# A change to a kernel

A Trainium2 kernel in raw Bass. Each change is traced through the code before it is run; then its result is given, and at the end why.

## The inputs

From the reference program:

~~~python
kernel_name = 'mk_prb_d1_jaxref_r8_17d34e'
~~~

The reference program's inputs, by name, type and shape:

~~~text
L0_attn_hidden_states: float32 [1, 1024, 256]
L0_attn_Wq: float32 [256, 256]
L0_attn_Wk: float32 [256, 256]
L0_attn_Wv: float32 [256, 256]
L0_attn_Wo: float32 [256, 256]
L0_attn_splat_positions: float32 [16, 8, 16]
L0_attn_splat_directions: float32 [16, 8, 16]
L0_attn_splat_log_scales: float32 [16, 8]
L0_attn_splat_log_amplitudes: float32 [16, 8]
L0_attn_directional_strength: float32 []
L0_attn_position_sensitivity: float32 []
L0_attn_gsa_strength: float32 []
L0_ffn_input_ids: int32 [4, 128]
L0_ffn_gate_w: float32 [16, 256]
L0_ffn_gate_b: float32 [16]
L0_ffn_W1: float32 [16, 176, 256]
L0_ffn_W3: float32 [16, 176, 256]
L0_ffn_W2: float32 [16, 256, 176]
L0_ffn_Ws1: float32 [176, 256]
L0_ffn_Ws3: float32 [176, 256]
L0_ffn_Ws2: float32 [256, 176]
~~~

## The kernel

This version passes the check below. Parts that the changes do not touch are left out, as marked.

~~~python
from contextlib import ExitStack
import concourse.bass as bass
from concourse import mybir
def bass_splat_attention_moe_layer(nc, x, wqkvo, params, w13, w2, ws13, ws2, out):
    f32, bf16, u32 = mybir.dt.float32, mybir.dt.bfloat16, mybir.dt.uint32
    ALU, ACT, AX = mybir.AluOpType, mybir.ActivationFunctionType, mybir.AxisListType
    T, D = x.shape
    P = 128
    NT = T // P
    KD = D // P
    H, NS, HD = 16, 8, 16
    E, I, CAP = 16, 176, 128
    I2 = I // 2
    CH = 512
    NC = T // CH
    TC = CH // P
    GH = 2
    NG = H // GH
    GW = GH * HD
    SPL = 3
    WB, XB, YB = 3, 2, 2
    QB = 3
    RUNS = [(0, 0, 3), (48, 1, 2), (80, 2, 1)]
    KR = HD * 6
    KS = KR + 2
    NEG = -1.0e30
    EPS = 1e-5
    SAFE = 40.0
    SCALE = HD ** -0.5
    xn_d = nc.dram_tensor("xn_scratch", (T, D), f32).ap()
    ye_d = nc.dram_tensor("ye_scratch", (E * CAP, D), f32).ap()
    gap_d = nc.dram_tensor("gap_scratch", (NG, 2, GH, T), bf16).ap()
    ctx = ExitStack()
    with ctx:
        def sb(name, shape, dt):
            return ctx.enter_context(nc.sbuf_tensor(name, shape, dt))
        def sem(name):
            return ctx.enter_context(nc.semaphore(name))
# ... lines 39 to 41 left out
        xnT = xx[:, 1, :].rearrange("p (k t) -> p k t", k=KD)
# ... lines 43 to 59 left out
        feat = [arena_o[:, 0:2, :], rest_[:, :, :]]
# ... lines 61 to 72 left out
        pv_sb = sb("pv_sb", [P, CH], f32)
# ... lines 74 to 80 left out
        ident = sb("ident", [P, P], f32)
# ... lines 82 to 91 left out
        NPRM = 2 * (2 * HD + 2)
# ... lines 93 to 95 left out
        PS, DS, GG = (prm[:, NPRM + n:NPRM + n + 1] for n in range(3))
        gw_sb = prm[:, NPRM + 3:NPRM + 3 + KD * E].rearrange("p (k e) -> p k e", k=KD)
        gb_sb = prm[:, NPRM + 3 + KD * E:].rearrange("p (o e) -> p o e", o=1)
        par = sb("par", [P, 15, 2], f32)
        (IS2, AMP, NSQ, NRM, RN, PD, PP, HI2, BG, BD, C1, C2, AC, BND, TMP) = [par[:, n, :] for n in range(15)]
        one = sb("one", [P, 5], f32)
# ... lines 102 to 114 left out
        g_ = [g_flat[:, n * P:(n + 1) * P].rearrange("p (n e) -> p n e", e=E) for n in range(11)] + [g_last[:, :, :]]
# ... lines 116 to 123 left out
        ps = ctx.enter_context(nc.psum_tensor("ps", [P, 8, CH], f32))
        psb = ps[:, :, :].rearrange("p b n -> p (b n)").bitcast(bf16).rearrange("p (b n) -> p b n", b=8)
        par_in, wqk_in, wvo_in, ws_in = (sem(n) for n in ("par_in", "wqk_in", "wvo_in", "ws_in"))
        consts, ones_set, ones_in = sem("consts"), sem("ones_set"), sem("ones_in")
# ... lines 128 to 132 left out
        first_part, squares, features = sem("first_part"), sem("squares"), sem("features")
        part_done = [sem(f"part_done{n}") for n in range(8)]
        pro_full = sem("pro_full")
        xn_out, ids_ready = sem("xn_out"), sem("ids_ready")
        qk_in = [sem(f"qk_in{n}") for n in range(QB)]
        f_in = [sem(f"f_in{n}") for n in range(2)]
        aux_full, aux_free, half_free = sem("aux_full"), sem("aux_free"), sem("half_free")
        std_ready, std_exp, gsa_ready, gsa_exp = sem("std_ready"), sem("std_exp"), sem("gsa_ready"), sem("gsa_exp")
        acc_full, acc_free = sem("acc_full"), sem("acc_free")
        last_full, last_out = sem("last_full"), sem("last_out")
        o_ready = sem("o_ready")
        shift_in = [sem(f"shift_in{n}") for n in range(NC)]
        mhl_ready = sem("mhl_ready")
        xe_in = [sem(f"xe_in{n}") for n in range(XB)]
        w_in = [sem(f"w_in{n}") for n in range(WB)]
        th_ready = sem("th_ready")
        ye_out = [sem(f"ye_out{n}") for n in range(YB)]
        gath_in = [sem(f"gath_in{n}") for n in range(NT)]
        y_out = sem("y_out")
        ident_ready, block_ready = sem("ident_ready"), sem("block_ready")
        second_rest, second_part = sem("second_rest"), sem("second_part")
        zeros_out, wide_ready = sem("zeros_out"), sem("wide_ready")
        own_in, own_plain, own_plain_read, own_full, own_read = (
            sem(n) for n in ("own_in", "own_plain", "own_plain_read", "own_full", "own_read"))
        own_step, gaps_ready = sem("own_step"), sem("gaps_ready")
        own_split, own_turned, own_rows, own_out = (sem(n) for n in ("own_split", "own_turned", "own_rows", "own_out"))
        block = ctx.enter_context(nc.Block())
        PRO = [("xnT", (0, 0)), ("xnT", (1, 0)), ("proj", (0, 0)), ("xnT", (0, 1)), ("xnT", (1, 1)),
               ("proj", (1, 0)), ("proj", (0, 1)), ("proj", (1, 1))]
        PRO += [("par", m) for m in range(2)]
        PRO += [("feat", (tc, w)) for tc in range(NC) for w in range(2)] + [("gate", 0)] + [("v", n) for n in range(NT // 2)]
        PRO += [("proj1", (s, tc)) for s in range(2) for tc in range(NC)]
        EMPTIES = {"xnT": "act", "par": "dve", "gate": "dve", "proj": "act", "feat": "act", "v": "v", "proj1": "act"}
        PB = 5
        pro_act, pro_dve = sem("pro_act"), sem("pro_dve")
        emptied = []
        for n, (kind, _) in enumerate(PRO):
            who = EMPTIES[kind]
            emptied.append(({"act": pro_act, "dve": pro_dve, "v": v_done}[who], 1 + sum(EMPTIES[k] == who for k, _ in PRO[:n])))
        N_ACT = sum(EMPTIES[k] == "act" for k, _ in PRO)
        N_DVE = sum(EMPTIES[k] == "dve" for k, _ in PRO)
        def emptied_at(task):
            return emptied[PRO.index(task)][1]
        def x_of(at):
            m, n = divmod(at, 4)
            return qk_half[m][:, n, :] if n < 2 else feat[m][:, n - 2, :]
        def part_of(at, part):
            m, n = divmod(at, 4)
            return split[:, n, part, m, :] if n < 2 else split[:, 2 + m, part, n - 2, :]
        def factor(at):
            return C1[:, at // 4:at // 4 + 1] if at % 4 == 2 else 1.0
        def rest_of_x(at):
            return rest_[:, at, :] if at < 2 else x_of(at)
        PAIRS = [(ic, 2 * p) for ic in range(NC) for p in range((ic + 1) * TC // 2)]
        NP = len(PAIRS)
        NU = 2 * NP
        NSLOT = 4 * NP
        max0 = [("max2", (h,)) for h in range(GH)] + [("max", (h, it, 0)) for h in range(GH) for it in range(2, TC)]
        max1 = [("max", (h, it, pc)) for h in range(GH) for it in range(TC, NT) for pc in range(2)]
        EARLY = 1
        def slotted(*lists):
            slots = [[] for _ in range(NSLOT)]
            for entries in lists:
                for at, t in entries:
                    slots[at].append(t)
            return slots
        ROUTE = 8
        CUM, IDS = 4, 7
        def spread_late(tasks, first, last):
            late_slots = [n for n in range(first, last + 1) if n % 4]
            return [(late_slots[len(late_slots) * n // len(tasks)], t) for n, t in enumerate(tasks)]
        def spread(tasks, first, last):
            return [(first + (last + 1 - first) * n // len(tasks), t) for n, t in enumerate(tasks)]
        def chain(steps, count, at, period):
            return [(at + period * (n // 2) + slot, (kind, n)) for n in range(count) for kind, slot in steps[n % 2]]
        SHARED = ((("sgu", 2), ("shT", 5), ("sy", 6)), (("sgu", 7), ("shT", 9), ("sy", 10)))
        EXPERT = ((("xT", 0), ("gu", 2), ("hT", 5), ("y", 6)), (("xT", 5), ("gu", 7), ("hT", 9), ("y", 10)))
        maxima = spread_late(max0, 0, 6) + [(9, ("shift", 0))] + spread_late(max1, 7, 20) + [(22, ("shift", 1))]
        LATER = 8
        first_rest = [(n // 2, ("pre", t)) for n, t in enumerate(max1[LATER:])] + [(4, ("pre", ("shift", 1)))]
        first_maxima = spread_late(max0, 5, 9) + [(12, ("shift", 0))] + spread_late(max1, 10, 20) + [(22, ("shift", 1))]
        HALF = [(2, ("square", 0)), (3, ("square", 1)),
# ... lines 215 to 218 left out
        LAST_FEAT = ("feat1", (1, 0))
        S_ROUTE, S_SHARED, S_EXPERT, S_ADD = (8, 31), (32, 148), 56, 156
        OWN_AT = (0, 3)
# ... lines 222 to 227 left out
        AT = {t: at for at, t in long}
        PLAN = []
# ... lines 230 to 243 left out
        END = [("rowsh", 0), ("oTh", 1), ("out", (TC, 1)), ("rowsh", 1), ("out", (TC + 2, 1))]
        PRE0 = max0 + [("shift", 0)]
        PRE1 = max1[0:LATER]
        AB = 3
        OWN_E = next(e for e in range(E) if AT["xT", e] >= OWN_AT[1] * NSLOT)
        UNBANKED = ("add", "route", "weights", "square", "p0", "p1", "rest", "third", "product")
# ... lines 250 to 257 left out
        DONE_BY = [sum(gg <= g for gg, _ in sequence) for g in range(NG)]
        BY_ACT = ("feat1", "hT", "shT")
# ... lines 260 to 263 left out
        TANH = [t for _, t in sequence if t[0] in ("gu", "sgu")]
        TURNED = [t for _, t in sequence if t[0] in ("hT", "shT")]
        DOWN = [t for _, t in sequence if t[0] in ("y", "sy")]
        def place(g, task):
            n = order_of[g, task]
            return 5 + n % AB, n + 1, freed[n][1]
        def full_of(task):
            return place(AT[task] // NSLOT, task)[1]
        def free_of(task):
            return place(AT[task] // NSLOT, task)[2]
        def shape_of(ic, jb):
            off = max(0, jb * P - ic * CH)
            return off, jb // TC == ic
        ROWS_QK = [(n, 2 * n + (1 - 2 * n) * step, h) for step in range(3) for n in range(2) for h in range(GH)]
        ROWS_F = [(n, 2 * n + (1 - 2 * n) * step, h, w) for step in range(3) for n in range(2) for h in range(GH)
                  for w in ((0, 1) if n == 0 and step < 2 else (None,))]
        N_QK, N_F = len(ROWS_QK), len(ROWS_F) + 1
        def load_qk_row(eng, g, b, j, done):
            n, run, h = ROWS_QK[j]
            row, part, num = RUNS[run]
            head = g * GH + h
            m, p0 = head * HD // P, head * HD % P
            src = split[p0:p0 + HD, 0, part:part + 1, m, :].to_broadcast((HD, num, T)) if n == 0 else split[p0:p0 + HD, 1, 0:num, m, :]
            eng.dma_start(stage[n][row:row + num * HD, b, h, :], src).then_inc(done, 16)
# ... lines 288 to 302 left out
        def shift_rows(eng, g, ic, to):
            eng.wait_ge(aux_free, place(g, ("shift", ic))[2])
            for h in range(GH):
                eng.dma_start(qs[KR:KS, to % QB, h, ic * CH:(ic + 1) * CH],
                              mT[h * 2 * TC:(h + 1) * 2 * TC, ic, :]).then_inc(shift_in[ic], 16)
        def wait_parts(eng, at, step):
            if step == 2:
                eng.wait_ge(part_done[at], 1)
            else:
                eng.wait_ge((first_part, second_part)[step], at + 1)
        @block.gpsimd
        def _(pool):
            steps = [0]
            def link(ins):
                steps[0] += 1
                ins.then_inc(pool_step, 1)
                pool.wait_ge(pool_step, steps[0])
            def select(t, op, fill, base, pattern, mult):
                return nc.gpsimd.affine_select(out=t, in_=t, compare_op=op, fill=fill, base=base,
                                               pattern=pattern, channel_multiplier=mult)
            link(nc.gpsimd.memset(ident[:, :], 0.0))
            select(ident[:, :], ALU.not_equal, 1.0, 0, [[-1, P]], 1).then_inc(ident_ready, 1)
            pool.wait_ge(ident_ready, 1)
            link(nc.gpsimd.memset(blockm[:, :, :], 1.0))
            for half in range(2):
                rows = blockm[64 * half:64 * half + 64, :, :]
                link(select(rows, ALU.is_ge, 0.0, 0, [[-NS, 8], [0, HD]], 1))
                ins = select(rows, ALU.is_ge, 0.0, NS - 1, [[NS, 8], [0, HD]], -1)
                ins.then_inc(block_ready, 1)
                pool.wait_ge(block_ready, half + 1)
            nc.gpsimd.memset(ones_b[:, :], 1.0).then_inc(ones_set, 1)
            pool.wait_ge(ones_set, 1)
            nc.gpsimd.memset(fq[KR:KS, 0, :, :], 0.0).then_inc(ones_set, 1)
            pool.wait_ge(ones_set, 2)
            nc.gpsimd.memset(ident_b[:, :], 0.0)
            nc.gpsimd.memset(mask_t[:, :], 0.0)
            nc.gpsimd.memset(mask_r[:, :], 0.0)
            link(nc.gpsimd.memset(upper[:, :], 1.0))
            select(ident_b[:, :], ALU.not_equal, 1.0, 0, [[-1, P]], 1)
            select(mask_t[:, :], ALU.is_ge, NEG, 0, [[1, P]], -1)
            select(mask_n, ALU.is_ge, NEG, 0, [[-1, P]], 1)
            link(select(upper[:, :], ALU.is_gt, 0.0, 0, [[1, P]], -1))
            pool.wait_ge(xn_ready, NT)
            nc.gpsimd.memset(v_full[:, :, :, HD:], 1.0)
            def count(t, pattern, mult, base=0):
                return nc.gpsimd.iota(t, pattern, base=base, channel_multiplier=mult, allow_small_or_imprecise_dtypes=True)
            count(tok[:, 0, :], [[0, NT]], 1)
            count(tok[:, 1, :], [[1, NT]], 0)
            count(iota_c[:, :], [[1, CAP]], 0)
            count(iota_r[:, :, :], [[0, NT], [-1, E]], 0, base=E)
            count(iota_s[:, :, :], [[0, NT], [CAP, E]], 0).then_inc(consts, 1)
            pool.wait_ge(wide_ready, 1)
            needed = pool.value_load(wide[0:1, 0:1], min_val=0, max_val=1)
            def own_rows_of(half, b, fb):
                pool.wait_ge(zeros_out, 16)
                pool.wait_ge(ones_in, 32)
                for at in range(4 * half, 4 * half + 4):
                    pool.wait_ge(part_done[at], 1)
                for g in range(half * NG // 2, (half + 1) * NG // 2):
                    pool.wait_ge(own_turned, g + 1)
                    pool.nop(nofuse=True)
                    for j in range(N_QK):
                        load_qk_row(pool, g, b, j, own_in)
                    for j in range(N_F - 1):
                        load_feature_row(pool, g, fb, j, own_in)
                    pool.wait_ge(own_rows, g + 1)
                    pool.nop(nofuse=True)
                    pool.dma_start(gap_d[g:g + 1, :, :, :].rearrange("o s h (i t) -> (o s h i) t", t=P),
                                   own_T[:, :]).then_inc(own_out, 16)
                    pool.wait_ge(own_out, (g + 1) * 16)
                    pool.nop(nofuse=True)
            with pool.If(needed > 0):
                own_rows_of(0, QB - 1, 1)
            pool.nop(nofuse=True).then_inc(gaps_ready, 1)
            def gather(e):
                nc.gpsimd.indirect_dma_start(
                    out=xe[:, e % XB, :], out_offset=None, in_=xn_d[:, :],
                    in_offset=bass.IndirectOffsetOnAxis(ap=ids_sb[:, e:e + 1], axis=0)).then_inc(xe_in[e % XB], 16)
            pool.wait_ge(ids_ready, 1)
            pool.wait_ge(xn_out, 16)
            pool.wait_ge(pro_full, len(PRO))
            for e in range(E):
                if e == OWN_E:
# ... lines 386 to 403 left out
        def _(sp):
# ... lines 405 to 434 left out
            def expert_in(e):
                up, down = (w13[e, :, :], w2[e, :, :]) if e < E else (ws13, ws2)
                sp.dma_start(w13_sb[:, e % WB, :, :], up.rearrange("(k p) i -> p k i", p=P)).then_inc(w_in[e % WB], 16)
                sp.dma_start(w2_sb[:, e % WB, :, :], down.rearrange("(k p) d -> p k d", p=I2)).then_inc(w_in[e % WB], 16)
            for g in range(NG):
                for at, tasks in enumerate(PLAN[g]):
# ... lines 441 to 463 left out
                    if g + 1 < NG:
                        if at == 0 and g + 1 == NG // 2:
                            for n in (6, 7):
                                sp.wait_ge(part_done[n], 1)
                        for j in range(2 * at, min(2 * at + 2, N_F)):
                            load_feature_row(sp, g + 1, (g + 1) % 2, j, f_in[(g + 1) % 2])
                    if g + 2 < NG and 0 <= at - 10 < N_QK:
                        if at == 10 and g + 2 == NG // 2:
                            for n in (4, 5):
                                sp.wait_ge(part_done[n], 1)
                        load_qk_row(sp, g + 2, (g + 2) % QB, at - 10, qk_in[(g + 2) % QB])
            for g, n in ((NG - 1, 0), (NG - 1, 2), (NG, TC), (NG, TC + 2)):
# ... lines 476 to 479 left out
        def _(act):
            A = nc.scalar.activation
            act.dma_start(prm[:, :], params).then_inc(par_in, 16)
            def root_of(c):
                act.wait_ge(var_ready, c + 1)
                A(vstd[:, 1, c * TC:(c + 1) * TC], vstd[:, 0, c * TC:(c + 1) * TC], ACT.Sqrt).then_inc(var_root, 1)
            def exponentials():
                act.wait_ge(par_in, 16)
                A(IS2, LS, ACT.Exp, scale=-2.0)
                A(AMP, LA, ACT.Exp)
                A(EG_, GG, ACT.Exp, scale=-1.0).then_inc(par_exp, 1)
            def from_proj(m, s, tc, b):
                cols = slice(tc * CH, (tc + 1) * CH)
                if (m, s, tc) == (1, 0, 0):
                    act.wait_ge(xn_out, 16)
                A(qk_half[m][:, s, cols], b, ACT.Copy).then_inc(pro_act, 1)
            def from_feat(m, tc, w, b, done):
                A(feat[m][:, w, tc * CH:(tc + 1) * CH], b, ACT.Exp if w == 0 else ACT.Tanh,
                  bias=(BG if w == 0 else BD)[:, m:m + 1]).then_inc(done, 1)
            def evacuate(task):
                kind, a = task
                n = PRO.index(task)
                act.wait_ge(pro_full, n + 1)
                b = ps[:, n % PB, :]
                if kind == "xnT":
                    k, tq = a
                    A(xnT[:, k, tq * CH:(tq + 1) * CH], b, ACT.Copy).then_inc(pro_act, 1)
                elif kind == "proj":
                    from_proj(0, *a, b)
# ... lines 509 to 515 left out
            def part0(at):
                m, n = divmod(at, 4)
                if n == 3:
                    act.wait_ge(features, m + 1)
                elif n < 2:
                    act.wait_ge(pro_act, emptied_at((("proj", "proj1")[m], (n, 1))))
                elif m == 0:
                    act.wait_ge(pro_act, emptied_at(("feat", (1, 0))))
                else:
                    act.wait_ge(half_free, free_of(("feat1", (1, 0))))
                A(part_of(at, 0), x_of(at), ACT.Copy, scale=factor(at)).then_inc(first_part, 1)
            def part1(at):
                act.wait_ge(second_rest, at + 1)
                A(part_of(at, 1), rest_of_x(at), ACT.Copy).then_inc(second_part, 1)
            root_of(0)
            act.wait_ge(norm_ready, 1)
            A(NRM, NSQ, ACT.Sqrt).then_inc(norm_root, 1)
            evacuate(("xnT", (0, 0)))
# ... lines 534 to 555 left out
            evacuate(("v", 1))
            act.wait_ge(gate_dve, 1)
            A(g_[2][:, :, :], g_[1][:, :, :], ACT.Exp, scale=-1.0).then_inc(gate_act, 1)
            evacuate(("v", 2))
            act.wait_ge(gate_dve, 2)
            A(g_[4][:, :, :], g_[3][:, :, :], ACT.Ln).then_inc(gate_act, 1)
            evacuate(("v", 3))
            evacuate(("proj1", (0, 0)))
            shift_rows(act, -1, 0, 0)
            evacuate(("proj1", (0, 1)))
            act.wait_ge(gate_dve, 3)
            A(g_[10][:, :, :], g_[11][:, :, :], ACT.Sqrt).then_inc(gate_act, 1)
            A(PRE_, GG, ACT.Exp)
            evacuate(("proj1", (1, 0)))
            evacuate(("proj1", (1, 1)))
            for at in range(4):
                act.wait_ge(part_done[at], 1)
            for g in range(NG):
                for p, (ic, jb) in enumerate(PAIRS):
                    for turn in range(4):
                        var, s = divmod(turn, 2)
                        ready, done = (std_ready, std_exp) if var == 0 else (gsa_ready, gsa_exp)
                        off, _ = shape_of(ic, jb + s)
                        act.wait_ge(ready, g * NU + (2 * p + s + 1))
                        to = probs0[:, p % 2, s, :, off:CH] if var == 0 else probs1[:, s, :, off:CH]
                        A(to, ps[:, 1 + 2 * s:3 + 2 * s, off:CH], ACT.Exp, scale=SCALE).then_inc(done, 1)
                        for kind, a in PLAN[g][4 * p + turn]:
                            if kind in ("gu", "sgu"):
                                bank, count, _ = place(g, (kind, a))
                                act.wait_ge(aux_full, count)
                                A(th, ps[:, bank, 0:I], ACT.Tanh, scale=0.5).then_inc(th_ready, 1)
                            elif kind in ("hT", "shT"):
                                bank, count, _ = place(g, (kind, a))
                                act.wait_ge(aux_full, count)
                                n = TURNED.index((kind, a))
                                if n:
                                    act.wait_ge(aux_full, full_of(DOWN[n - 1]))
                                A(hT, ps[0:I2, bank, 0:2 * P].rearrange("p (k c) -> p k c", k=2), ACT.Copy).then_inc(half_free, 1)
                            elif kind == "square":
                                act.wait_ge(pro_act, emptied_at(("proj1", (a, 1))))
                                A(sq[1][:, a, :], qk_half[1][:, a, :], ACT.Square).then_inc(squares, 1)
                            elif kind == "feat1":
                                bank, count, _ = place(g, (kind, a))
                                act.wait_ge(aux_full, count)
                                from_feat(1, *a, ps[:, bank, :], half_free)
                            elif kind == "p0":
                                part0(a)
                            elif kind == "p1":
                                part1(a)
        @block.tensor
        def _(pe):
            M = nc.tensor.matmul
            pe.wait_ge(ident_ready, 1)
            def proj(m, s, tc, b):
                for k in range(KD):
                    last = M(b, wt[:, s, k, m * P:(m + 1) * P], xnT[:, k, tc * CH:(tc + 1) * CH],
                             start=k == 0, stop=k == KD - 1)
                return last
            def features_of(m, tc, w, b):
                cols = slice(tc * CH, (tc + 1) * CH)
                steps = ((1, qk_half[m]), (0, sq[m])) if w == 0 else ((2, qk_half[m]),)
                for n, (row, src) in enumerate(steps):
                    for s in range(2):
                        side = slice(64 * s, 64 * s + 64)
                        last = M(b[side, :], gT[:, m, row, side], src[:, s, cols], start=n == 0, stop=n == len(steps) - 1)
                return last
            def prologue(n):
                kind, a = PRO[n]
                if n >= PB:
                    pe.wait_ge(*emptied[n - PB])
                b = ps[:, n % PB, :]
                if kind == "xnT":
                    k, tq = a
                    for i in range(TC):
                        t = tq * TC + i
                        pe.wait_ge(xn_ready, t + 1)
                        last = nc.tensor.transpose(b[:, i * P:(i + 1) * P], xn[:, t, k * P:(k + 1) * P], ident[:, :])
                elif kind == "par":
                    pe.wait_ge(gw_ready, 1)
                    for w in range(3):
                        nc.tensor.transpose(b[:, w * P:(w + 1) * P], gwide[:, a, w, :], ident[:, :])
                    last = nc.tensor.transpose(b[0:1, 3 * P:4 * P], BND[:, a:a + 1], ident[:, :])
                elif kind == "gate":
                    pe.wait_ge(par_in, 16)
                    pe.wait_ge(pro_act, emptied_at(("xnT", (KD - 1, NC - 1))))
                    for t in range(NT):
                        for k in range(KD):
                            last = M(b[:, t * E:(t + 1) * E], xnT[:, k, t * P:(t + 1) * P], gw_sb[:, k, :],
                                     start=k == 0, stop=k == KD - 1)
                elif kind in ("proj", "proj1"):
                    pe.wait_ge(wqk_in, 32)
                    pe.wait_ge(pro_act, emptied_at(("xnT", (KD - 1, a[1]))))
                    last = proj(0 if kind == "proj" else 1, *a, b)
                elif kind == "feat":
                    pe.wait_ge(pro_dve, 1)
                    pe.wait_ge(squares, 4)
                    pe.wait_ge(pro_act, emptied_at(("proj", (1, 1))))
                    last = features_of(0, *a, b)
                else:
                    pe.wait_ge(wvo_in, 32)
                    for i in range(2):
                        for k in range(KD):
                            last = M(b[:, i * D:(i + 1) * D], xnT[:, k, (2 * a + i) * P:(2 * a + i + 1) * P],
                                     wt[:, 2, k, :], start=k == 0, stop=k == KD - 1)
                last.then_inc(pro_full, 1)
            def weights_of(kind, a):
                return a % WB if kind in ("gu", "y") else WB - 1 if a < NT // 2 else E % WB
            def aux(g, t, pr):
                kind, a = t
                if kind in UNBANKED and t not in (("route", CUM), ("route", IDS)):
                    return
                bank, count, _ = place(g, t)
                b = ps[:, bank, :]
                if count > AB:
                    pe.wait_ge(*freed[count - 1 - AB])
# ... lines 671 to 677 left out
                elif kind == "max":
                    h, it, pc = a
                    n0, n1 = pc * CH, min((it + 1) * P, (pc + 1) * CH)
                    masked = g <= EARLY and n1 == (it + 1) * P
                    ins = M(b[:, 0:n1 - n0], qs[0:KR, pr, h, it * P:(it + 1) * P], ks[0:KR, pr, h, n0:n1], start=True, stop=not masked)
                    if masked:
                        ins = M(b[:, n1 - n0 - P:n1 - n0], ident_b[:, :], mask_n, start=False, stop=True)
                elif kind == "shift":
                    pe.wait_ge(mhl_ready, (g + 1) * NC + (a + 1))
                    ins = nc.tensor.transpose(psb[0:2 * GH * TC, bank, 0:P],
                                              mhl[:, a, :, :, :].rearrange("p h s c -> p (h s c)"), ident_b[:, :])
# ... lines 689 to 701 left out
                elif kind == "feat1":
                    if a[1] == 0:
                        pe.wait_ge(squares, 6)
                    pe.wait_ge(pro_act, emptied_at(("proj1", (1, 1))))
                    ins = features_of(1, *a, b)
                elif kind == "xT":
# ... lines 708 to 731 left out
                elif kind == "oT":
                    pe.wait_ge(acc_free, g * NC if a == 1 else g * NC + 1)
                    for i in range(TC):
                        ins = nc.tensor.transpose(b[:, i * P:(i + 1) * P], pv_sb[:, i * P:(i + 1) * P], ident[:, :])
# ... lines 736 to 739 left out
                elif kind == "rowsh":
                    pe.wait_ge(o_ready, (NG - 1) * NC + 1 + (a + 1))
                    for i in range(2):
                        ins = nc.tensor.transpose(b[:, i * P:(i + 1) * P], o_nat[:, TC + 2 * a + i, P:2 * P], ident[:, :])
                elif kind == "rows":
                    k, tq = a
                    pe.wait_ge(o_ready, NG // 2 * NC if k == 0 else (NG - 1) * NC + tq + 1)
                    for i in range(TC):
                        ins = nc.tensor.transpose(b[:, i * P:(i + 1) * P], o_nat[:, tq * TC + i, k * P:(k + 1) * P], ident[:, :])
                else:
# ... lines 750 to 752 left out
                    for kk in halves:
# ... lines 754 to 756 left out
                        else:
                            pe.wait_ge(aux_free, place(NG // 2 if kk == 0 else NG - 1, ("rows", (kk, tq)))[2])
                    for i in range(2):
                        for kk in halves:
# ... lines 761 to 779 left out
            def splat(g, p, s):
                ic, jb = PAIRS[p]
                pr = g % 2
                off, _ = shape_of(ic, jb + s)
                pe.wait_ge(std_exp, g * NU + (2 * p + s + 1))
                for h in range(GH):
                    ins = M(ps[:, 1 + 2 * s + h, off:CH], fk[:, pr, h, (jb + s) * P:(jb + s + 1) * P],
                            fq[:, pr, h, ic * CH + off:(ic + 1) * CH], start=False, stop=True,
                            skip_group_check=True)
                ins.then_inc(gsa_ready, 1)
            def pv(g, p):
                ic, jb = PAIRS[p]
                if jb == 0 and g * NC + ic > 0:
                    pe.wait_ge(acc_free, g * NC + ic)
                for s in range(2):
                    off, _ = shape_of(ic, jb + s)
# ... lines 796 to 808 left out
            def own(half, b, fb):
                with pe.Fori(half * NG // 2, (half + 1) * NG // 2) as g:
                    pe.wait_ge(own_in, (g + 1) * (16 * (N_QK + N_F - 1)))
                    for n in range(GH * NT):
                        h, it = divmod(n, NT)
                        cols = [(pc, pc * CH, min((it + 1) * P, (pc + 1) * CH)) for pc in range(it // TC + 1)]
                        pe.wait_ge(own_read, g * (GH * NT) + (n + 1))
                        for pc, n0, n1 in cols:
                            diag = n1 == (it + 1) * P
                            ins = M(ps[:, 5 + pc, 0:n1 - n0], qs[0:KR, b, h, it * P:(it + 1) * P], ks[0:KR, b, h, n0:n1],
                                    start=True, stop=not diag)
                            if diag:
                                ins = M(ps[:, 5 + pc, n1 - n0 - P:n1 - n0], ident_b[:, :], mask_n, start=False, stop=True)
                        ins.then_inc(own_plain, 1)
                        pe.wait_ge(own_plain_read, g * (GH * NT) + (n + 1))
                        for pc, n0, n1 in cols:
                            ins = M(ps[:, 5 + pc, 0:n1 - n0], fq[0:KR, fb, h, it * P:(it + 1) * P], fk[0:KR, fb, h, n0:n1],
                                    start=False, stop=True, skip_group_check=True)
                        ins.then_inc(own_full, 1)
                    pe.wait_ge(own_split, g + 1)
                    nc.tensor.transpose(psb[0:2 * GH * NT, 7, 0:P], own_hl[:, :, :, :].rearrange("p s h n -> p (s h n)"),
                                        ident_b[:, :]).then_inc(own_turned, 1)
                    pe.wait_ge(own_rows, g + 1)
# ... lines 832 to 846 left out
            for n, t in enumerate(PRE1):
                aux(-1, t, 0)
                if n % 2 and n_p + 1 + n // 2 < len(PRO):
                    prologue(n_p + 1 + n // 2)
            pe.wait_ge(pro_dve, N_DVE)
            pe.wait_ge(pro_act, N_ACT)
            pe.wait_ge(v_done, NT // 2)
# ... lines 854 to 859 left out
                    def slot(n):
                        for t in PLAN[g][4 * p + n]:
                            if t[0] == "pre":
                                aux(-1, t[1], 0)
                                continue
                            if t[0] in ("max", "max2"):
                                pe.wait_ge(qk_in[(g + 1) % QB], ((g + 1) // QB + 1) * (16 * N_QK))
                            aux(g, t, (g + 1) % QB)
# ... lines 868 to 896 left out
        def _(dve):
            V = nc.vector
            steps = [0]
            def link(ins):
                steps[0] += 1
                ins.then_inc(dve_step, 1)
                dve.wait_ge(dve_step, steps[0])
            def tt(out, a, b, op):
                return V.tensor_tensor(out, a, b, op)
            def rest_of(at):
                dve.wait_ge(first_part, at + 1)
                if at in (4, 5):
                    dve.wait_ge(half_free, free_of(LAST_FEAT))
                V.scalar_tensor_tensor(out=rest_of_x(at), in0=x_of(at), scalar=factor(at),
                                       in1=part_of(at, 0), op0=ALU.mult, op1=ALU.subtract).then_inc(second_rest, 1)
            def third_of(at):
                dve.wait_ge(second_rest, at + 1)
                dve.wait_ge(second_part, at + 1)
                tt(part_of(at, 2), rest_of_x(at), part_of(at, 1), ALU.subtract).then_inc(part_done[at], 1)
            def moments(c):
                for t in range(c * TC, (c + 1) * TC):
                    dve.wait_ge(x_in[t // 2], 16)
                    ins = V.bn_stats(stats[:, t, :], acc[:, t, :])
                link(ins)
            def variance(c):
                for t in range(c * TC, (c + 1) * TC):
                    ins = V.bn_aggr(mv[:, t, :], stats[:, t, :])
                link(ins)
                V.tensor_scalar(vstd[:, 0, c * TC:(c + 1) * TC], mv[:, c * TC:(c + 1) * TC, 1], EPS, None, ALU.add).then_inc(var_ready, 1)
            def normalise(c):
                dve.wait_ge(var_root, c + 1)
                link(V.reciprocal(vstd[:, 0, c * TC:(c + 1) * TC], vstd[:, 1, c * TC:(c + 1) * TC]))
                for t in range(c * TC, (c + 1) * TC):
                    V.tensor_scalar(xn[:, t, :], acc[:, t, :], mv[:, t, 0:1], vstd[:, 0, t:t + 1],
                                    ALU.subtract, ALU.mult).then_inc(xn_ready, 1)
            def square(s, tc):
                cols = slice(tc * CH, (tc + 1) * CH)
                dve.wait_ge(pro_act, emptied_at(("proj", (s, tc))))
                tt(sq[0][:, s, cols], qk_half[0][:, s, cols], qk_half[0][:, s, cols], ALU.mult).then_inc(squares, 1)
            moments(0)
# ... lines 937 to 946 left out
            def over_dims(col):
                return col.unsqueeze(2).to_broadcast((P, 2, HD))
# ... lines 949 to 971 left out
            link(V.tensor_scalar(blendw[:, 2:3], B_, 0.15, 0.03, ALU.mult, ALU.min))
            V.scalar_tensor_tensor(out=BND, in0=AC, scalar=AD, in1=AC, op0=ALU.mult, op1=ALU.add)
            link(V.reduce_sum(PD, tmp16[:, 0, :, :], AX.X))
            V.tensor_scalar(blendw[:, 3:4], blendw[:, 2:3], 1.0, None, ALU.mult)
            V.tensor_scalar(blendw[:, 0:1], blendw[:, 2:3], -1.0, 1.0, ALU.mult, ALU.add)
            V.tensor_scalar(blendw[:, 1:2], blendw[:, 2:3], -1.0, 1.0, ALU.mult, ALU.add)
            V.tensor_scalar(BD, PD, -1.0, None, ALU.mult).then_inc(gw_ready, 1)
            G = [g[:, :, :] for g in g_]
            R = [r_[:, n, :] for n in range(16)]
            def row(r):
                return r.unsqueeze(2).to_broadcast((P, NT, E))
            for s, tc in ((0, 0), (1, 0), (0, 1)):
                square(s, tc)
            rest_of(0)
            square(1, 1)
            for m in range(2):
                n = PRO.index(("par", m))
                dve.wait_ge(pro_full, n + 1)
                V.reduce_sum(bound[:, m * NS:(m + 1) * NS], ps[0:1, n % PB, 3 * P:3 * P + 64].rearrange("p (h n) -> p h n", n=NS), AX.X)
                V.tensor_copy(gT[:, m, :, :], ps[:, n % PB, 0:3 * P].rearrange("p (w c) -> p w c", w=3)).then_inc(pro_dve, 1)
            dve.wait_ge(pro_dve, 2)
            link(V.reduce_max(bound[:, H:H + 1], bound[:, 0:H], AX.X))
            V.tensor_scalar(wide[:, :], bound[:, H:H + 1], SAFE / SCALE, None, ALU.is_gt).then_inc(wide_ready, 1)
            def gate():
                n = PRO.index(("gate", 0))
                dve.wait_ge(pro_full, n + 1)
                V.tensor_copy(G[0], ps[:, n % PB, 0:NT * E].rearrange("p (n e) -> p n e", e=E)).then_inc(pro_dve, 1)
                dve.wait_ge(pro_dve, 3)
                V.scalar_tensor_tensor(out=G[1], in0=G[0], scalar=-1.0, in1=G[0], op0=ALU.mult, op1=ALU.max).then_inc(gate_dve, 1)
                V.tensor_scalar(G[5], G[0], 0.0, None, ALU.max)
            def plus_one():
                dve.wait_ge(gate_act, 1)
                V.tensor_scalar(G[3], G[2], 1.0, None, ALU.add).then_inc(gate_dve, 1)
            def corrected():
                dve.wait_ge(gate_dve, 2)
                link(V.tensor_scalar(G[6], G[3], -1.0, None, ALU.add))
                link(V.tensor_scalar(G[7], G[6], 0.0, None, ALU.is_equal))
                link(tt(G[6], G[6], G[7], ALU.add))
                V.reciprocal(G[8], G[6])
                link(tt(G[9], G[7], G[2], ALU.mult))
                link(tt(G[8], G[8], G[2], ALU.mult))
            def softplus():
                dve.wait_ge(gate_act, 2)
                link(tt(G[8], G[8], G[4], ALU.mult))
                link(tt(G[8], G[8], G[9], ALU.add))
                tt(G[11], G[8], G[5], ALU.add).then_inc(gate_dve, 1)
            choose, score, oh = G[11], G[10], [G[2], G[5]]
            def top(k):
                link(V.reduce_max(R[0], choose, AX.X))
                link(tt(G[1], choose, row(R[0]), ALU.is_ge))
                link(tt(G[1], G[1], iota_r[:, :, :], ALU.mult))
                link(V.reduce_max(R[1], G[1], AX.X))
                link(tt(oh[k], G[1], row(R[1]), ALU.is_equal))
            def taken(k):
                link(tt(G[1], oh[k], score, ALU.mult))
                link(V.reduce_sum(R[2 + k], G[1], AX.X))
            def digits_of(k):
                for d in range(2):
                    tt(digits[:, :, k, d, :], oh[k], row(tok[:, d, :]), ALU.mult)
            def slot_of(k):
                tt(G[9], oh[k], G[7], ALU.mult)
                link(tt(G[1], oh[k], G[8], ALU.mult))
                V.reduce_sum(R[6], G[9], AX.X)
                link(V.reduce_sum(R[7], G[1], AX.X))
                link(V.tensor_scalar(R[8], R[6], float(CAP), None, ALU.is_lt))
                tt(R[9], R[2 + k], R[5], ALU.mult)
                link(tt(R[10], R[7], R[8], ALU.mult))
                tt(pairw[:, k, :], R[9], R[8], ALU.mult)
                V.tensor_copy(gidx[:, k, :], R[10])
                tt(at_slot[k], iota_c[:, :].unsqueeze(1).to_broadcast((P, NT, CAP)),
                   R[6].unsqueeze(2).to_broadcast((P, NT, CAP)), ALU.is_equal).then_inc(slots_ready, 1)
            def route(g, k):
# ... lines 1044 to 1059 left out
                elif k == IDS:
                    bank, full, count = place(g, ("route", IDS))
                    dve.wait_ge(aux_full, full)
                    raw, number = r_[:, 10:14, :].rearrange("p a n -> p (a n)"), r_[:, 14:16, :].rearrange("p a n -> p (a n)")
                    V.tensor_copy(raw, ps[:, bank, 0:2 * E]).then_inc(aux_free, 1)
                    dve.wait_ge(aux_free, count)
                    link(V.scalar_tensor_tensor(out=number, in0=raw[:, E:2 * E], scalar=float(P), in1=raw[:, 0:E],
                                                op0=ALU.mult, op1=ALU.add))
                    V.tensor_copy(ids_sb[:, :], number).then_inc(ids_ready, 1)
                elif k == CUM:
                    bank, full, count = place(g, ("route", CUM))
                    dve.wait_ge(aux_full, full)
                    V.tensor_copy(G[7], ps[:, bank, 0:NT * E].rearrange("p (n e) -> p n e", e=E)).then_inc(aux_free, 1)
                    dve.wait_ge(aux_free, count)
                    link(tt(G[8], G[7], iota_s[:, :, :], ALU.add))
                else:
                    if k == CUM + 1:
                        dve.wait_ge(pro_full, len(PRO))
                    slot_of(k - CUM - 1)
            def masked_max(row, to):
                return V.tensor_tensor_reduce(row, row, mask_r[:, CH - row.shape[1]:CH], 1.0, NEG, ALU.add, ALU.max, to)
            def aux(g, t):
                kind, a = t
                if kind == "route":
# ... lines 1084 to 1104 left out
                elif kind == "max":
# ... lines 1106 to 1112 left out
                    if t == max0[-1] or t == max1[-1]:
# ... lines 1114 to 1120 left out
                        link(V.tensor_copy(mhl[:, ic, :, 0, :], mneg[:, 0, :, :]))
                        tt(mhl[:, ic, :, 1, :], mneg[:, 0, :, :], mhl[:, ic, :, 0, :], ALU.subtract).then_inc(mhl_ready, 1)
                elif kind == "shift":
                    if g >= 0:
                        dve.wait_ge(shift_in[a], (g + 1) * 32)
                    V.tensor_copy(mT[:, a, :], psb[0:2 * GH * TC, bank, 0:P]).then_inc(aux_free, 1)
                elif kind == "xT":
                    V.tensor_copy(xeT, b[:, 0:D].rearrange("p (k c) -> p k c", k=KD)).then_inc(aux_free, 1)
                elif kind in ("gu", "sgu"):
                    n = TANH.index(t)
# ... lines 1131 to 1160 left out
                elif kind == "rowsh":
                    V.tensor_copy(oT[:, 1, CH + 2 * a * P:CH + 2 * (a + 1) * P], b[:, 0:2 * P]).then_inc(aux_free, 1)
                elif kind == "rows":
                    k, tq = a
                    V.tensor_copy(oT[:, k, tq * CH:(tq + 1) * CH], b).then_inc(aux_free, 1)
                else:
                    n, k = a
                    dst = acc[:, n:n + 2, :].rearrange("p n d -> p (n d)")
                    tt(dst, b, dst, ALU.add).then_inc(aux_free, 1)
                    dve.wait_ge(aux_free, count)
            def evac_half(a):
                dve.wait_ge(last_full, a + 1)
                V.tensor_copy(pv_sb[:, 2 * a * P:2 * (a + 1) * P], ps[:, 0, 2 * a * P:2 * (a + 1) * P]).then_inc(last_out, 1)
            def evac(of, ic):
                dve.wait_ge(acc_full, of * NC + ic + 1)
                V.tensor_copy(pv_sb[:, :], ps[:, 0, :]).then_inc(acc_free, 1)
            def product(m):
                if m == 0:
                    dve.wait_ge(pro_act, emptied_at(("feat", (1, 1))))
                else:
                    dve.wait_ge(half_free, free_of(LAST_FEAT))
                V.scalar_tensor_tensor(out=feat[m][:, 1, :], in0=feat[m][:, 0, :], scalar=C2[:, m:m + 1], in1=feat[m][:, 1, :],
                                       op0=ALU.mult, op1=ALU.mult).then_inc(features, 1)
            rest_of(1)
            third_of(0)
            third_of(1)
            product(0)
            rest_of(2)
            rest_of(3)
            third_of(2)
            third_of(3)
            dve.wait_ge(wide_ready, 1)
            needed = dve.value_load(wide[0:1, 0:1], min_val=0, max_val=1)
            def own(half):
                both = ps[:, 5:7, :].rearrange("p b n -> p (b n)")
                with dve.Fori(half * NG // 2, (half + 1) * NG // 2) as g:
                    for n in range(GH * NT):
                        h, it = divmod(n, NT)
                        dve.wait_ge(own_plain, g * (GH * NT) + (n + 1))
                        V.reduce_max(own_mx[:, 0, h, it:it + 1], both[:, 0:(it + 1) * P], AX.X).then_inc(own_plain_read, 1)
                        dve.wait_ge(own_full, g * (GH * NT) + (n + 1))
                        V.reduce_max(own_mx[:, 1, h, it:it + 1], both[:, 0:(it + 1) * P], AX.X).then_inc(own_read, 1)
                    dve.wait_ge(own_plain_read, g * (GH * NT) + GH * NT)
                    dve.wait_ge(own_read, g * (GH * NT) + (GH * NT + 1))
                    tt(own_mx[:, 2, :, :], own_mx[:, 0, :, :], own_mx[:, 1, :, :], ALU.subtract).then_inc(own_step, 1)
                    dve.wait_ge(own_step, g * 2 + 1)
                    V.tensor_copy(own_hl[:, 0, :, :], own_mx[:, 2, :, :]).then_inc(own_step, 1)
                    dve.wait_ge(own_step, g * 2 + 2)
                    tt(own_hl[:, 1, :, :], own_mx[:, 2, :, :], own_hl[:, 0, :, :], ALU.subtract).then_inc(own_split, 1)
                    dve.wait_ge(own_turned, g + 2)
                    V.tensor_copy(own_T[:, :], psb[0:2 * GH * NT, 7, 0:P]).then_inc(own_rows, 1)
            with dve.If(needed > 0):
                V.memset(own_mx[:, :, :, :], 0.0).then_inc(own_read, 1)
                dve.wait_ge(own_read, 1)
                V.memset(own_hl[:, :, :, :], 0.0).then_inc(own_turned, 1)
                dve.wait_ge(own_turned, 1)
                own(0)
            gate()
            for t in max0[0:2]:
                aux(-1, t)
            plus_one()
            for t in max0[2:]:
                aux(-1, t)
            aux(-1, ("shift", 0))
            for t in PRE1[0:2]:
                aux(-1, t)
            corrected()
            for t in PRE1[2:4]:
                aux(-1, t)
            softplus()
            for t in PRE1[4:]:
                aux(-1, t)
            for g in range(NG):
                for n in range(NSLOT):
                    if n == 0 and g:
                        evac(g - 1, 1)
                    if n == 8:
                        evac(g, 0)
                    if n == 20 and g == NG - 1:
                        evac_half(0)
                    for t in PLAN[g][n]:
                        if t[0] == "pre":
                            aux(-1, t[1])
                        else:
                            aux(g, t)
                if g + 1 == OWN_AT[1]:
                    with dve.If(needed > 0):
                        own(1)
            evac_half(1)
            for t in END:
                aux(NG, t)
    return nc
_INS = ["x", "wqkvo", "params", "w13", "w2", "ws13", "ws2"]
def kernel(**inputs):
    import numpy as np
# ... lines 1256 to 1258 left out
    def a(name):
        return np.asarray(inputs[name])
    def c(v):
        return np.ascontiguousarray(v)
# ... lines 1263 to 1269 left out
    scalars = np.stack([a("L0_attn_position_sensitivity").reshape(()), a("L0_attn_directional_strength").reshape(()),
                        a("L0_attn_gsa_strength").reshape(())])
    gate = a("L0_ffn_gate_w").T.reshape(2, 128, 16).transpose(1, 0, 2).reshape(128, 32)
    laid = {
        "x": x.reshape(x.shape[1], x.shape[2]),
# ... lines 1275 to 1284 left out
    for name in _INS:
        v = c(laid[name])
        arrays[f"in_{name}_dram"] = v
        args.append(nc.dram_tensor(f"in_{name}_dram", v.shape, mb.dt.from_np(v.dtype), kind="ExternalInput").ap())
    out = nc.dram_tensor("out_dram", (x.shape[1], x.shape[2]), mb.dt.from_np(x.dtype), kind="ExternalOutput").ap()
# ... lines 1290 to 1293 left out
~~~

## The check

Each version is built for the chip and then run in the instruction-level simulator with its race detector on. The run must end, and the outputs must be finite and agree with the reference within bounds. A version can fail by a data race, a semaphore race, a deadlock, NaN or inf, wrong values, a read of memory that it has not written, or a refusal by the build. The simulator fills memory that was never written with NaN and refuses most reads of bytes that still belong to an earlier tile.

## Change 1, to the kernel above

~~~diff
--- before.py
+++ after.py
@@ -160,9 +160,10 @@
         PRO = [("xnT", (0, 0)), ("xnT", (1, 0)), ("proj", (0, 0)), ("xnT", (0, 1)), ("xnT", (1, 1)),
                ("proj", (1, 0)), ("proj", (0, 1)), ("proj", (1, 1))]
         PRO += [("par", m) for m in range(2)]
-        PRO += [("feat", (tc, w)) for tc in range(NC) for w in range(2)] + [("gate", 0)] + [("v", n) for n in range(NT // 2)]
+        PRO += [("feat", (tc, w)) for tc in range(NC) for w in range(2)] + [("gateT", 0), ("v", 0), ("gate", 0)]
+        PRO += [("v", n) for n in range(1, NT // 2)]
         PRO += [("proj1", (s, tc)) for s in range(2) for tc in range(NC)]
-        EMPTIES = {"xnT": "act", "par": "dve", "gate": "dve", "proj": "act", "feat": "act", "v": "v", "proj1": "act"}
+        EMPTIES = {"xnT": "act", "par": "dve", "gateT": "dve", "gate": "dve", "proj": "act", "feat": "act", "v": "v", "proj1": "act"}
         PB = 5
         pro_act, pro_dve = sem("pro_act"), sem("pro_dve")
         emptied = []
@@ -351,6 +352,10 @@
             count(iota_c[:, :], [[1, CAP]], 0)
             count(iota_r[:, :, :], [[0, NT], [-1, E]], 0, base=E)
             count(iota_s[:, :, :], [[0, NT], [CAP, E]], 0).then_inc(consts, 1)
+            for at in (2, 3):
+                pool.wait_ge(second_rest, at + 1)
+                pool.wait_ge(second_part, at + 1)
+                nc.gpsimd.tensor_tensor(part_of(at, 2), rest_of_x(at), part_of(at, 1), ALU.subtract).then_inc(part_done[at], 1)
             pool.wait_ge(wide_ready, 1)
             needed = pool.value_load(wide[0:1, 0:1], min_val=0, max_val=1)
             def own_rows_of(half, b, fb):
@@ -635,13 +640,18 @@
                     for w in range(3):
                         nc.tensor.transpose(b[:, w * P:(w + 1) * P], gwide[:, a, w, :], ident[:, :])
                     last = nc.tensor.transpose(b[0:1, 3 * P:4 * P], BND[:, a:a + 1], ident[:, :])
-                elif kind == "gate":
+                elif kind == "gateT":
                     pe.wait_ge(par_in, 16)
                     pe.wait_ge(pro_act, emptied_at(("xnT", (KD - 1, NC - 1))))
+                    for k in range(KD):
+                        for tq in range(NC):
+                            last = M(b[32 * tq:32 * tq + E, :], gw_sb[:, k, :], xnT[:, k, tq * CH:(tq + 1) * CH],
+                                     start=k == 0, stop=k == KD - 1)
+                elif kind == "gate":
+                    pe.wait_ge(pro_dve, emptied_at(("gateT", 0)))
                     for t in range(NT):
-                        for k in range(KD):
-                            last = M(b[:, t * E:(t + 1) * E], xnT[:, k, t * P:(t + 1) * P], gw_sb[:, k, :],
-                                     start=k == 0, stop=k == KD - 1)
+                        rows = slice(32 * (t // TC), 32 * (t // TC) + E)
+                        last = nc.tensor.transpose(b[:, t * E:(t + 1) * E], pv_sb[rows, t % TC * P:(t % TC + 1) * P], ident[rows, rows])
                 elif kind in ("proj", "proj1"):
                     pe.wait_ge(wqk_in, 32)
                     pe.wait_ge(pro_act, emptied_at(("xnT", (KD - 1, a[1]))))
@@ -996,7 +1006,7 @@
                 n = PRO.index(("gate", 0))
                 dve.wait_ge(pro_full, n + 1)
                 V.tensor_copy(G[0], ps[:, n % PB, 0:NT * E].rearrange("p (n e) -> p n e", e=E)).then_inc(pro_dve, 1)
-                dve.wait_ge(pro_dve, 3)
+                dve.wait_ge(pro_dve, emptied_at(("gate", 0)))
                 V.scalar_tensor_tensor(out=G[1], in0=G[0], scalar=-1.0, in1=G[0], op0=ALU.mult, op1=ALU.max).then_inc(gate_dve, 1)
                 V.tensor_scalar(G[5], G[0], 0.0, None, ALU.max)
             def plus_one():
@@ -1184,11 +1194,15 @@
             rest_of(1)
             third_of(0)
             third_of(1)
+            n = PRO.index(("gateT", 0))
+            dve.wait_ge(pro_full, n + 1)
+            for tq in range(NC):
+                rows = slice(32 * tq, 32 * tq + E)
+                ins = V.tensor_copy(pv_sb[rows, :], ps[rows, n % PB, :])
+            ins.then_inc(pro_dve, 1)
             product(0)
             rest_of(2)
             rest_of(3)
-            third_of(2)
-            third_of(3)
             dve.wait_ge(wide_ready, 1)
             needed = dve.value_load(wide[0:1, 0:1], min_val=0, max_val=1)
             def own(half):
@@ -1221,14 +1235,12 @@
             plus_one()
             for t in max0[2:]:
                 aux(-1, t)
+            corrected()
             aux(-1, ("shift", 0))
-            for t in PRE1[0:2]:
-                aux(-1, t)
-            corrected()
-            for t in PRE1[2:4]:
+            for t in PRE1[0:1]:
                 aux(-1, t)
             softplus()
-            for t in PRE1[4:]:
+            for t in PRE1[1:]:
                 aux(-1, t)
             for g in range(NG):
                 for n in range(NSLOT):
~~~

### Trace

1. The hunks in order.
   - PRO gains `("gateT", 0)`, and `("v", 0)` moves in front of `("gate", 0)`. EMPTIES gives gateT to "dve".
   - Pool subtracts for parts 2 and 3, touching `split`, `feat[0]` and `part_done[2..3]`.
   - PE: gateT does matmuls into rows 32*tq. gate becomes eight transposes of `pv_sb` slices against `ident[rows, rows]`.
   - `gate()` waits on a computed count.
   - DVE copies gateT from PSUM to `pv_sb`; `third_of(2)` and `third_of(3)` go.
   - `corrected()` and `softplus()` move earlier among the maxima.

2. Indices. T = 1024 follows from the four xnT entries and CH = 512, so NT = 8, KD = 2, NC = 2, TC = 4. The order is xnT/proj 0–7, par 8–9, feat 10–13, gateT 14, v0 15, gate 16, v1–v3 17–19, proj1 20–23. Banks n % 5: gateT 4, v0 0, gate 1. The pro_dve counts are par 1 and 2, gateT 3, gate 4. `dve.wait_ge(pro_dve, emptied_at(("gate", 0)))` is 4, matching the increment just before it. N_DVE becomes 4. These counts agree.

3. Bank reuse. gateT (14) waits on emptied[9], pro_dve 2. v0 waits on feat (0,0), gate on feat (0,1), v3 on gateT at pro_dve 3, proj1 at 21 on gate at pro_dve 4. Each bank is read out before its next write.

4. Can the new DVE wait `dve.wait_ge(pro_full, n + 1)` (15) hang? PE tasks 10–14 need emptied[5..9]: proj evacuations on ACT and the par copies on DVE. feat also needs `squares` 4, issued earlier on DVE. None needs an ACT step past proj (1,1). ACT waits on DVE's later `product(0)` only in part0(3), and product(0) itself waits for feat (1,1), so ACT has passed the proj evacuations by then. There is no cycle here.

5. Can PE hang at `pe.wait_ge(pro_dve, emptied_at(("gateT", 0)))`? DVE reaches that copy after third_of(1), which needs ACT's part1(1). In the old program part1(0) to part1(3) had to precede ACT's wait on gate_dve 1, which directly follows `evacuate(("v", 1))`. So they precede the v1 evacuation, and v0, the last PE result ACT could need first, now comes before gate. That is presumably why v0 moved. It closes.

6. The moved softplus. It waits for gate_act 2, which ACT gives after evacuating v2 (18). With PRE1[0] emptied, PE may issue up to PRE1[3], since AB = 3. Could v2 sit behind PRE1[4]? The loop issues at most `n_p + 1 .. n_p + 4`, and all 24 tasks must be issued before `pe.wait_ge(pro_act, N_ACT)` can be met, so n_p is at least 19 if the prologue completes. v2 is then ahead of the loop. The assignment of n_p is left out, so its agreement with the longer PRO cannot be seen. `corrected()` waits for gate_dve 2, which plus_one on the same engine gives. It closes as far as printed.

7. Pool subtracts. For at = 2 and 3 the operands are `split[:, 2, 2, 0..1, :]`, `feat[0][:, 0..1, :]` and `split[:, 2, 1, 0..1, :]`, all SBUF, which GPSIMD may use. The waits second_rest 3, 4 and second_part 3, 4 cover the writers: DVE's `rest_of` in order 2, 3, and ACT's `part1`, one engine per semaphore. Pool increments part_done only after its write. Its If on `needed` waits part_done[0..3], and Pool has issued its own two by then. ACT waits for part_done 0–3 before the group loop, so later writes derived from its exponentials are ordered. Aliases of `arena_o` and the gate buffers are in left-out lines and cannot be judged.

8. gateT matmuls. Stationary `gw_sb[:, k, :]` is [128,16], moving is [128,512], output rows 0–15 and 32–47 of bank 4. k is the outer loop, so two groups are open at once. Does tq = 1's start clear tq = 0's bits? The Trainium skill's PSUM page makes the zero region a bank by the written 32-partition quadrants. The groups lie in quadrants 0 and 1, so they are independent. They are different column tiles with all 128 rows, and those may share a bank. It closes.

9. DVE copies rows 0–15 and 32–47 to `pv_sb`, incrementing on the second. Both operands of each copy lie in one quadrant. VectorE is strict FIFO, so the later copy's increment comes after the earlier one. The first later overwrite, `evac(0, 0)`, waits acc_full, far behind the transposes on PE. The transposes read exactly the rows written, so no unwritten bytes are read.

10. gate transposes. `rows = slice(32 * (t // TC), 32 * (t // TC) + E)`. Trips t = 0..3 read partitions 0–15, t = 4..7 partitions 32–47. Each has K = 16, input [16,128], identity [16,16] with ones on its diagonal, output `b[:, t*E:(t+1)*E]`: 128 partitions, 16 fp32 columns, bank 1. Columns are 0–15 at t = 0, 48–63 at t = 3, 64–79 at t = 4, 112–127 at t = 7. The values and layout match what `gate()` reads as `(n e)`.

11. Which row tiles do these use? The TensorEngine page takes the row of the tile position from the operands' start partition: row 0 for t ≤ 3, row 32 for t ≥ 4, each within 32 rows. MATMULs in distinct row groups run concurrently there, about 4 ns apart at the start. Trips 3 and 4 are adjacent in PE's stream, with nothing between them, and both write bank 1 in all four quadrants.

12. Does anything order them? The PSUM page says different row tiles may not access the same bank at once, that software must synchronise them, and that two such writes into one bank and quadrant raise the collision at 4 or more fp32 columns. Each write here has 16. Disjoint columns do not help, since the conflict goes by bank and quadrant. The only wait in the branch, on pro_dve, comes before the loop, and the sole increment is on t = 7. PE order is issue and completion order but does not stop overlap across row groups. The question stays open to a fault: no line closes it.

13. The finding ranks first: trips 3 and 4 of gate write bank 1 from row tiles 0 and 32 unordered. Deadlock and counter questions closed on the printed lines; n_p and buffer aliases are unseen. The remaining doubt is whether the race detector separates PE's row tiles or takes PE's queue as ordered, which would let the version pass. The forecast is a PSUM bank conflict in the gate transposes, with a pass as the close alternative.

Verdict before the run: it fails with a data race (chance of passing: 45 in 100).

### Result

The version failed with a data race.

~~~text
PsumBankConflict: PSUM bank conflict (core 0): PE WRITE(ps) and the earlier PE WRITE(ps) both use PSUM bank 1, partitions 0-31, and nothing orders them: the earlier instruction is PE instruction #56 and engine PE is only synchronized with PE instructions through #48. PSUM collision: two Tensor Engine matmuls from different row tiles (stationary operands at SBUF partitions 0 and 32, tiling mode 32x128) write the same PSUM bank quadrant (partitions 0-127 and 0-127) without ordering. The PE array runs different row tiles of one tiling mode concurrently; on trn2 this is NRT error 1004 (PSUM_COLLISION) at 4 or more fp32 columns per matmul and silently wrong sums at 1-2 columns.
Prior Instruction I-1668 :  PE Matmult out=[dt.float32@ps_set+560:[[4096, 128], [1, 16]]] in=[dt.float32@ident_set:[[128, 16], [1, 16]], dt.float32@pv_sb_set+384:[[512, 16], [1, 128]]] start_tensor_calc=True stop_tensor_calc=True is_transpose=True tile_size=(32, 128) tile_position=(0, 0) 
Current Instruction I-1669 :  PE Matmult out=[dt.float32@ps_set+576:[[4096, 128], [1, 16]]] in=[dt.float32@ident_set+4128:[[128, 16], [1, 16]], dt.float32@pv_sb_set+16384:[[512, 16], [1, 128]]] start_tensor_calc=True stop_tensor_calc=True is_transpose=True tile_size=(32, 128) tile_position=(32, 0) 
~~~

## Trying a fix

Steps 11 and 12 found it: the message's bank 1 pair, `ps` offsets 560 and 576, is trips 3 and 4 of gate, at tile positions (0, 0) and (32, 0). One repair is to have trip 4 wait for trip 3's completion.

~~~diff
--- before.py
+++ after.py
@@ -166,5 +166,5 @@
         EMPTIES = {"xnT": "act", "par": "dve", "gateT": "dve", "gate": "dve", "proj": "act", "feat": "act", "v": "v", "proj1": "act"}
         PB = 5
-        pro_act, pro_dve = sem("pro_act"), sem("pro_dve")
+        pro_act, pro_dve, gate_turned = sem("pro_act"), sem("pro_dve"), sem("gate_turned")
         emptied = []
         for n, (kind, _) in enumerate(PRO):
@@ -653,4 +653,7 @@
                         rows = slice(32 * (t // TC), 32 * (t // TC) + E)
                         last = nc.tensor.transpose(b[:, t * E:(t + 1) * E], pv_sb[rows, t % TC * P:(t % TC + 1) * P], ident[rows, rows])
+                        if t == TC - 1:
+                            last.then_inc(gate_turned, 1)
+                            pe.wait_ge(gate_turned, 1)
                 elif kind in ("proj", "proj1"):
                     pe.wait_ge(wqk_in, 32)
~~~

Trip 3 increments `gate_turned` on completion and PE waits for 1 before trip 4, so the row tiles no longer overlap. Trips 0 to 3 share one row tile, as do 4 to 7. The increment needs no other engine, so the wait cannot deadlock, and the `pro_full` counts stay. One semaphore is added. The risk left is a second fault behind this one, in the left-out `n_p` or in buffer aliases under the moved DVE and Pool work. Chance of passing: 84 in 100.

The patched version passed the check.

The pass confirms that the wait on `gate_turned` orders the two row tiles and that no second fault showed in the simulator; the patched version was not run on a chip. The patch cures the fault and keeps the whole change. It gives up the overlap of trips 3 and 4 of `gate`. The wait is not the only possible repair: a separate PSUM bank for each row tile, with `gate()` reading both, would also serve. The Pool subtracts and the moved DVE steps were not tested alone.

## Why change 1 failed

The deciding rule is in the message and in the Trainium skill's PSUM page: different row tiles may not write one bank and quadrant at the same time, and software must order them. The earlier gate matmuls read all 128 rows, so no second row tile existed.

The hazard is one of the chip: the skill measures error 1004 for such writes at 4 or more fp32 columns per matmul. This kernel on a chip: not run.

The trace in hindsight. The forecast was right. Steps 10 to 12 decided it, and they hold: the row start changes between t = 3 and t = 4, with one bank, 16 columns and no wait between. Step 13's doubt, whether the detector separates PE's row tiles, is settled: it does. The pass of the patched version, which keeps the Pool subtracts and the moved `corrected()` and `softplus()`, supports steps 4 to 7 in the simulator. Step 6 leaned on the unseen setting of `n_p`, and step 7 left the buffer aliases open; the pass shows no fault from either.

To carry over. When a change makes TensorE matmuls or transposes read fewer than 128 partitions from differing start partitions, check that no two row tiles of one tiling mode write one PSUM bank and quadrant without a wait or an explicit drain between them; disjoint columns and queue order do not suffice.
